# A change to a kernel

A Trainium2 kernel in raw Bass. Each change is traced through the code before it is run; then its result is given, and at the end why.

## The inputs

From the reference program:

~~~python
kernel_name = 'mk_perceiver_d1_seqx_r2_e246e9'
~~~

The reference program's inputs, by name, type and shape:

~~~text
x: float32 [8, 64, 512]
ctx_1024: float32 [8, 1601, 512]
L0_xattn_Wq: float32 [512, 512]
L0_xattn_bq: float32 [512]
L0_xattn_Wk: float32 [512, 512]
L0_xattn_bk: float32 [512]
L0_xattn_Wv: float32 [512, 512]
L0_xattn_bv: float32 [512]
L0_xattn_Wo: float32 [512, 512]
L0_xattn_bo: float32 [512]
L0_attn_Wk: float32 [512, 64]
L0_attn_Wv: float32 [512, 64]
L0_attn_Wq: float32 [8, 512, 64]
L0_attn_Wp: float32 [512, 512]
L0_attn_bp: float32 [512]
L0_ffn_rW: float32 [512, 8]
L0_ffn_rb: float32 [8]
L0_ffn_W1: float32 [8, 512, 2048]
L0_ffn_b1: float32 [8, 2048]
L0_ffn_W2: float32 [8, 2048, 512]
L0_ffn_b2: float32 [8, 512]
L0_ffn_sW1: float32 [2, 512, 2048]
L0_ffn_sb1: float32 [2, 2048]
L0_ffn_sW2: float32 [2, 2048, 512]
L0_ffn_sb2: float32 [2, 512]
~~~

## The kernel

This version passes the check below. Parts that the changes do not touch are left out, as marked.

~~~python
from contextlib import ExitStack
import concourse.bass as bass
from concourse import mybir
F32 = mybir.dt.float32
F32R = mybir.dt.float32r
BF16 = mybir.dt.bfloat16
U32 = mybir.dt.uint32
I32 = mybir.dt.int32
ALU = mybir.AluOpType
ACT = mybir.ActivationFunctionType
AX = mybir.AxisListType
P = 128
D = 512
NB = 8
NQ = 64
SKV = 1601
PARTS = [(0, 256), (256, 256), (512, 256), (768, 256), (1024, 256), (1280, 321)]
NPT = len(PARTS)
WID = 322
EPS = 1e-5
XSCALE = float(32) ** -0.5
ASCALE = float(512) ** -0.5
NE = 8
HID = 2048
NPART = NPT * NB
# ... lines 26 to 32 stand in the diff
NDIR = 7
NSLOT = NCH + 2 * NSH + 1
ROUTE = NCH + 15
PLACE = ROUTE + 2
STEPS = ((0, "w"), (2, "turn"), (3, "q"), (4, "kv"), (5, "sc"), (8, "pt"), (11, "pr"), (13, "t3"), (14, "g"))
LAST_TILE = (0, 1, 2, 3, 4, 5, 5, 6, 7, 8, 8, 9, 10, 11, 12)
def first(i):
    return PER * (i // NPT) + 2 * (i % NPT)
def chunks_of(i):
    return 3 if i % NPT == NPT - 1 else 2
def width(i):
    return PARTS[i % NPT][1]
def chunk(n):
    b, r = divmod(n, PER)
    q = min(r // 2, NPT - 1)
    k = r - 2 * q
    return b * NPT + q, k, min(P, PARTS[q][1] - k * P)
def key_groups(slot):
    early, late = [], []
    for i in range(1, NPART):
        f = first(i - 1)
        if chunks_of(i - 1) == 2:
            early += [(i, 0)] * (slot == f) + [(i, 2)] * (slot == f + 1)
            late += [(i, 1)] * (slot == f) + [(i, 3)] * (slot == f + 1)
        else:
            early += [(i, 0)] * (slot == f) + [(i, 2)] * (slot == f + 1) + [(i, 3)] * (slot == f + 2)
            late += [(i, 1)] * (slot == f)
    return early, late
def ending(slot, lag):
    b, r = divmod(slot - (PER - 1) - lag, PER)
    return b if r == 0 and 0 <= b < NB else None
def finished(slot):
    den, nrm = [], []
    for b in range(NB):
        lag = slot - PER * b - (PER - 1)
        last = b == NB - 1
# ... lines 69 to 72 left out
            nrm.append((b, 2, 2))
    return den, nrm
def normalised_by(b):
    return 6 * b + (3 if b == NB - 1 else 6)
# ... lines 77 to 93 stand in the diff
        early, late = key_groups(n)
        for d, what in STEPS:
            if tile(n, d) is not None:
                uses.append((what, tile(n, d)))
# ... lines 98 to 104 left out
def build(nc, x, ctx0, ctx1, ctx2, ctx3, ctx4, ctx5, wq, bq, wk, bk, wv, bv, wo, bo, ak, av, aq, ap_, abp, rw, rb,
          w1, b1, w2, b2, out):
    ctxs = [ctx0, ctx1, ctx2, ctx3, ctx4, ctx5]
    st = ExitStack()
# ... lines 109 to 117 stand in the diff
        epsb = sb("epsb", [P, 1])
        xres = sb("xres", [P, 4, D])
        xn = sb("xn", [P, 4, D])
        xT = sb("xT", [P, 4, D])
# ... lines 122 to 129 left out
        bot = sb("bot", [P, D])
        bpt = sb("bpt", [P, D])
# ... lines 132 to 137 left out
        b2t = sb("b2t", [10, D])
        akt = sb("akt", [P, 4, 128])
        avt = sb("avt", [P, 4, 128])
        xa = sb("xa", [P, D])
        xaT = sb("xaT", [P, 4, P])
        sm = sb("sm", [P, D])
# ... lines 144 to 181 left out
        def sb1(name, shape, dt=F32):
            return part1.enter_context(nc.sbuf_tensor(name, shape, dt))
        wkh = sb1("wkh", [P, 4, D], F32R)
        wkl = sb1("wkl", [P, 4, D], F32R)
        wvh = sb1("wvh", [P, 4, D], F32R)
        wvl = sb1("wvl", [P, 4, D], F32R)
        cxh = sb1("cxh", [P, 2, 4, WID], F32R)
        cxl = sb1("cxl", [P, 2, 4, WID], F32R)
        ctxt = sb1("ctxt", [P, 4 * WID])
        kk = sb1("kk", [P, 2, 4, WID])
        va = sb1("va", [P, VR, D])
# ... lines 193 to 199 stand in the diff
        wkt = tt[:, 0:2, :].rearrange("p a (c n) -> p (a c) n", c=2)
        wvt = qc
        dacc = xn[:, :, :].rearrange("p (a c) n -> p a (c n)", a=2)
        cU = xT[:, 0, :].rearrange("p (a g q) -> p a g q", a=2, g=4)
# ... lines 204 to 206 left out
        wsh1, wsl1 = sb("wsh1", [P, 2048], F32R), sb("wsl1", [P, 2048], F32R)
        wsh2, wsl2 = sb("wsh2", [P, 2048], F32R), sb("wsl2", [P, 2048], F32R)
        xBh = sb("xBh", [P, 4, 256], F32R)
        xBl = sb("xBl", [P, 4, 256], F32R)
        hh = sb("hh", [P, 4, D], F32R)
        hl = sb("hl", [P, 4, D], F32R)
        sb("pad0", [P, 312])
        xr = sb("xr", [P, 2, D])
        GT = sb("GT", [P, 2, D], F32R)
        late_ring = [sb(f"ring{i}", [P, 2048]) for i in range(5, 8)]
        sb("pad1", [P, 32])
        ring = [sb(f"ring{i}", [P, 2048]) for i in range(3)] + early_ring + late_ring
        wsh, wsl = [sb("wsh0", [P, 2048], F32R), wsh1, wsh2], [sb("wsl0", [P, 2048], F32R), wsl1, wsl2]
        hr = sb("hr", [P, 2, D])
        iota512 = sb("iota512", [P, D])
        xh, xl = (xAh, xBh), (xAl, xBl)
        hg = hr
        hTh = hh[:, :, :].rearrange("p a (b k) -> p (a b) k", b=4)
        hTl = hl[:, :, :].rearrange("p a (b k) -> p (a b) k", b=4)
        yh = xAh[:, 0:2, :].rearrange("p b k -> p (b k)")
        yl = xAl[:, 0:2, :].rearrange("p b k -> p (b k)")
# ... lines 228 to 231 left out
        xrows = nc.dram_tensor("xrows", (4 * P, D), F32, kind="Internal").ap()
        table = nc.dram_tensor("table", (NBLK * P, 3), F32, kind="Internal").ap()
        yrows = nc.dram_tensor("yrows", (2 * 4 * P + NBLK * P, D), F32, kind="Internal").ap()
        names = (
# ... lines 236 to 247 stand in the diff
        b1_in = [st.enter_context(nc.semaphore(f"b1_{k}_in")) for k in range(NBLK)]
# ... lines 249 to 257 stand in the diff
            return 32 + 8 * k + 4 * kind + q
        def unit_split(m):
            return m if m < 32 else unit_routed(*divmod(m - 32, 4), 1)
        def slot(n):
            return n % NR
        def ring_value(n):
            return 16 * (n // NR + 1)
# ... lines 265 to 273 stand in the diff
        def wait_rows(e, l, t):
            if t < 3:
                e.wait_ge(s["xa_pool"], 2 * t + l)
            else:
                e.wait_ge(s["xa_dve"], l)
        def sync(e):
            def load_ctx(i):
                n = width(i)
                e.dma_start(ctxt[:, 0:4 * n], ctxs[i % NPT][i // NPT]).then_inc(s["ctx_in"], 16)
# ... lines 283 to 289 left out
            for dst, src in ((bqt[:], bq), (bvt[:], bv), (bot[:], bo), (bpt[:], abp), (rbt[:], rb), (rwt[:], rw),
                             (b1s[:, 0, :], b1[8]), (b1s[:, 1, :], b1[9]), (b2t[:], b2), (akt[:], ak), (avt[:], av)):
                e.dma_start(dst, src).then_inc(s["small_in"], 16)
            def store_rows(t):
                wait_rows(e, 2, t)
                e.dma_start(xrows[P * t:P * t + P, :], xa[:]).then_inc(s["rows_in"], 16)
            def load_shared(n):
                e_, r = divmod(n % 16, 8)
                q, kind = divmod(r, 2)
                e.dma_start(ring[slot(n)][:], (w1, w2)[kind][8 + e_, q]).then_inc(ring_in[slot(n)], 16)
            e.wait_ge(s["cl_dve"], 1)
            load_ctx(1)
            e.wait_ge(s["cl_pool"], 1)
# ... lines 303 to 305 left out
            for n in range(NCH):
                for i in range(3, NPART):
                    if first(i - 2) - 2 == n:
                        e.wait_ge(s["cl_pool"], i - 1)
                        load_ctx(i)
                if n == 3:
# ... lines 312 to 314 left out
                    e.wait_ge(s["k2_pool"], 1)
# ... lines 316 to 318 left out
                if n == NCH - 12:
# ... lines 320 to 333 left out
                if tile(n, 12) is not None:
                    store_rows(tile(n, 12))
            def wait_slot(n):
# ... lines 337 to 339 left out
                else:
                    k, r = divmod(m - 32, 8)
                    kind, q = divmod(r, 4)
# ... lines 343 to 347 left out
            for n in range(3, 5):
                load_shared(n)
            e.wait_ge(s["p_pe"], NCH)
            e.wait_ge(s["da_pool"], NCH)
            for n in range(5, 8):
                load_shared(n)
            store_rows(2)
            for n in range(8, 32):
                if n == 23:
                    store_rows(3)
                if n == 11:
                    e.wait_ge(s["wo_pe"], 4)
                    e.dma_start(wqt[:], aq).then_inc(s["aq_in"], 16)
# ... lines 361 to 367 left out
            def load_block(k):
                ex = e.value_load(kint[0:1, k:k + 1], min_val=0, max_val=7)
                e.dma_start(b1r[:, k, :], b1[ex]).then_inc(b1_in[k], 16)
                for kind in (0, 1):
                    for q in range(4):
                        n = unit_routed(k, q, kind)
                        wait_slot(n)
                        e.dma_start(ring[slot(n)][:], (w1, w2)[kind][ex, q]).then_inc(ring_in[slot(n)], 16)
# ... lines 376 to 392 left out
        def pool(e):
            e.memset(ident[:], 0.0).then_inc(s["const_pool"], 1)
            e.wait_ge(s["const_pool"], 1)
            e.affine_select(out=ident[:], in_=ident[:], compare_op=ALU.not_equal, fill=1.0, base=0,
                            pattern=[[-1, P]], channel_multiplier=1).then_inc(s["const_pool"], 1)
            e.wait_ge(s["const_pool"], 2)
            e.memset(mask[:], 0.0).then_inc(s["mask_pool"], 1)
            e.wait_ge(s["mask_pool"], 1)
            e.affine_select(out=mask[0:64, :], in_=mask[0:64, :], compare_op=ALU.is_ge, fill=-1e30, base=0,
                            pattern=[[-1, 64]], channel_multiplier=1).then_inc(s["mask_pool"], 1)
            e.wait_ge(s["mask_pool"], 2)
            e.affine_select(out=mask[64:128, :], in_=mask[64:128, :], compare_op=ALU.is_ge, fill=-1e30, base=0,
                            pattern=[[-1, 64]], channel_multiplier=1).then_inc(s["mask_pool"], 1)
            e.wait_ge(s["mask_pool"], 3)
            e.memset(tri[:], 1.0).then_inc(s["iota_pool"], 1)
            e.wait_ge(s["iota_pool"], 1)
            e.affine_select(out=tri[:], in_=tri[:], compare_op=ALU.is_ge, fill=0.0, base=-1, pattern=[[1, P]],
                            channel_multiplier=-1).then_inc(s["iota_pool"], 1)
            e.wait_ge(s["iota_pool"], 2)
            e.iota(iotai[:, 0:P], pattern=[[1, P]], base=0, channel_multiplier=0).then_inc(s["iota_pool"], 1)
            e.wait_ge(s["iota_pool"], 3)
            e.iota(iotai[:, P:P + 120], pattern=[[1, 15], [0, 8]], base=0,
                   channel_multiplier=0).then_inc(s["iota_pool"], 1)
            e.wait_ge(s["iota_pool"], 4)
            e.iota(toki[:], pattern=[[P, 4]], base=0, channel_multiplier=1).then_inc(s["iota_pool"], 1)
            e.wait_ge(s["iota_pool"], 5)
# ... lines 419 to 425 stand in the diff
                e.wait_ge(s["ch_act"], i + 1)
                e.tensor_tensor(lo, src, hi.bitcast(F32), ALU.subtract).then_inc(s["cl_pool"], 1)
            def sums(n):
                kn, w, y = chunk(n)[2], n % TR, (n // PER) % 2
                e.wait_ge(s["f_dve"], 2 * n + 2)
                if n:
                    e.wait_ge(s["da_pool"], n)
                if n % PER == 0:
                    if n >= 2 * PER:
                        e.wait_ge(s["d_pe"], n // PER - 1)
                    else:
                        e.wait_ge(s["q_pe"], 4)
                    e.tensor_copy(dacc[0:kn, y, :], tt[0:kn, w, :]).then_inc(s["da_pool"], 1)
                else:
                    e.tensor_tensor(dacc[0:kn, y, :], dacc[0:kn, y, :], tt[0:kn, w, :],
                                    ALU.add).then_inc(s["da_pool"], 1)
            def biased(t):
                wait_rows(e, 1, t)
                e.tensor_tensor(xres[:, t, :], xres[:, t, :], bpt[:], ALU.add).then_inc(s["bp_pool"], 1)
            def rows(l, t):
                e.wait_ge(s["rstd_act"], 2 * norm(l, t) + 2)
                if l == 1 and t:
                    e.wait_ge(s["rows_in"], 16 * t)
                e.tensor_scalar(xa[:], xres[:, t, :], mv[:, t, 0:1], rstd[:, t:t + 1], ALU.subtract,
                                ALU.mult).then_inc(s["xa_pool"], 1)
            def attention_scaled(t):
                e.wait_ge(s["nrm_dve"], t + 1)
                e.tensor_tensor(smv, smv, rs[:].unsqueeze(2).to_broadcast([P, 8, 64]), ALU.mult).then_inc(s["nm_pool"], 1)
            def split_lo(t):
                c = slice(P * (t % 2), P * (t % 2) + P)
                e.wait_ge(s["xh_act"], t + 1)
                e.tensor_tensor(xl[t // 2][:, :, c], xaT[:], xh[t // 2][:, :, c].bitcast(F32),
                                ALU.subtract).then_inc(s["xl_pool"], 1)
            e.memset(K2[:], 0.0).then_inc(s["k2_pool"], 1)
# ... lines 460 to 478 left out
            e.iota(iotaw, pattern=[[1, D]], base=0, channel_multiplier=0).then_inc(s["wide_pool"], 1)
# ... lines 480 to 515 left out
        def pe(e):
# ... lines 517 to 524 left out
            def first_keys():
                n = width(0)
                for h in range(2):
                    for x_, (a, b) in enumerate(((0, 0), (1, 0), (0, 1))):
                        if (h, x_) == (0, 0):
                            e.wait_ge(s["wkh_act"], 1)
                            e.wait_ge(s["ch_act"], 1)
                        elif x_ == 0:
                            e.wait_ge(s["wkh_act"], 2)
                        elif x_ == 1:
                            e.wait_ge(s["wkl_dve"], h + 1)
                        elif h == 0:
# ... lines 537 to 544 left out
            def keys(i, g):
                u, n = i % 2, width(i)
                n += n % 2
                dst = take("k", i, g)
                if g == 0:
                    e.wait_ge(s["ch_act"], i + 1)
                    e.wait_ge(s["cl_pool"], i)
                for c in range(4):
                    for x_, (a, b) in enumerate(three):
                        m = e.matmul(dst[:, 0:n], (wkh, wkl)[a][:, c, g * P:(g + 1) * P], (cxh, cxl)[b][:, u, c, 0:n],
                                     start=(c == 0 and x_ == 0), stop=(c == 3 and x_ == 2))
                m.then_inc(s["k_pe"], 1)
            def values(n):
                i, k, kn = chunk(n)
                u = i % 2
                dst = take("v", n)
                if n == 0:
                    e.wait_ge(s["wvl_dve"], 1)
                for c in range(4):
                    for x_, (a, b) in enumerate(three):
                        m = e.matmul(dst[0:kn, :], (cxh, cxl)[a][:, u, c, k * P:k * P + kn], (wvh, wvl)[b][:, c, :],
                                     start=(c == 0 and x_ == 0), stop=(c == 3 and x_ == 2))
# ... lines 567 to 588 stand in the diff
                e.wait_ge(s["proj_read"], use["v", n] + 1)
                e.wait_ge(s["f_dve"], 2 * n + 2)
                if head and b >= 2:
                    e.wait_ge(s["cr_dve"], normalised_by(b - 2))
                for g in range(4):
# ... lines 594 to 611 stand in the diff
                if t == 3:
                    warm(30, dst)
                e.wait_ge(s["cr_dve"], normalised_by(2 * t + 1))
                e.wait_ge(s["wo_in"], 16 * (t + 1))
                for kk in range(4):
                    m = e.matmul(dst[:], cT[:, kk, :], wot[:, kk, :], start=(kk == 0), stop=(kk == 3))
                m.then_inc(s["wo_pe"], 1)
            def turn(t, dst):
                e.wait_ge(s["xn_dve"], t + 1)
                for c in range(4):
                    m = e.transpose(dst[:, c * P:(c + 1) * P], xn[:, t, c * P:(c + 1) * P], ident[:])
                m.then_inc(s["xt_pe"], 1)
            def gate(t):
                dst = take("g", t)
                e.wait_ge(s["proj_read"], use["t3", t] + 1)
                for c in range(4):
                    m = e.matmul(dst[:, 0:8], xaT[:, c, :], rwt[:, c, :], start=(c == 0), stop=(c == 3))
                m.then_inc(s["gate_pe"], 1)
            def turn_third(t):
                dst = take("t3", t)
                wait_rows(e, 2, t)
                for c in range(4):
                    m = e.transpose(dst[:, c * P:(c + 1) * P], xa[:, c * P:(c + 1) * P], ident[:])
                m.then_inc(s["t3_pe"], 1)
            def turn_rows(t):
                dst = take("turn", t)
                wait_rows(e, 1, t)
                for c in range(4):
                    m = e.transpose(dst[:, c * P:(c + 1) * P], xa[:, c * P:(c + 1) * P], ident[:])
                m.then_inc(s["xa_pe"], 1)
            def self_queries(t):
                dst = take("q", t)
# ... lines 644 to 650 left out
            def self_keys(t):
                dst = take("kv", t)
# ... lines 653 to 659 left out
            def self_scores(t):
                dst = take("sc", t)[:].rearrange("p (r m b s) -> p r m b s", r=2, m=2, b=2)
                e.wait_ge(s["proj_read"], use["kv", t] + 1)
                for b in range(2):
                    for mp in range(2):
                        c0 = 256 * b + 128 * mp
# ... lines 666 to 668 left out
            def turn_attention(t):
                dst = take("pt", t)
                if t < 3:
                    e.wait_ge(s["nm_pool"], t + 1)
                else:
                    e.wait_ge(s["nrm_dve"], 5)
                for hp in range(4):
                    m = e.transpose(dst[:, P * hp:P * hp + P], sm[:, P * hp:P * hp + P], ident[:])
                m.then_inc(s["pt_pe"], 1)
            def attended(t, b):
                dst = take("o", t, b)
                r = slice(64 * b, 64 * b + 64)
                e.wait_ge(s["proj_read"], use["pt", t] + 1)
                e.matmul(dst[:], V2[r, :], pT[r, :], start=True, stop=True).then_inc(s["o_pe"], 1)
            def self_output(t):
                dst = take("pr", t)
                e.wait_ge(s["proj_read"], use["o", t, 1] + 1)
                e.wait_ge(s["ap_in"], 16 * (t + 1))
                for hp in range(4):
                    m = e.matmul(dst[:], oT[:, P * hp:P * hp + P], wqt[:, hp, :], start=(hp == 0), stop=(hp == 3))
                m.then_inc(s["pr_pe"], 1)
            e.wait_ge(s["ones_dve"], 1)
            warm(60, bank[7])
            first_keys()
            e.wait_ge(s["const_pool"], 2)
            for t in range(4):
                turn(t, bank[(2, 3, 6, 7)[t]])
            e.wait_ge(s["wq_in"], 16)
            e.wait_ge(s["xt_act"], 2)
            e.wait_ge(s["xt_dve"], 2)
            for g in range(4):
                dst = bank[(6, 7, 2, 3)[g]]
                for c in range(4):
                    m = e.matmul(dst[:], wqt[:, c, g * P:(g + 1) * P], xT[:, c, :], start=(c == 0), stop=(c == 3))
# ... lines 703 to 705 left out
            def shared_up(s_):
                p, r = divmod(s_, NSH)
                un = unit_shared(s_, 0)
                if s_ % 2 == 0:
# ... lines 710 to 723 stand in the diff
                            m = e.matmul(dst, w_[un % 3][:, 512 * c + col:512 * c + col + 128], x_[p][:, c, :],
                                         start=(k_ == 0), stop=(k_ == 11))
                            k_ += 1
                m.then_inc(s["hu_pe"], 1)
            def shared_down(s_):
                p, r = divmod(s_, NSH)
                un = unit_shared(s_, 1)
                if s_ % 2 == 0:
                    e.wait_ge(s["wl_dve"], un + 1)
                e.wait_ge(s["hd_dve"], 2 * s_ + 2)
                if s_ == 0:
                    e.wait_ge(s["f_dve"], 2 * NCH)
                elif s_ == NSH:
                    e.wait_ge(s["cr_dve"], normalised_by(NB - 1))
                for i in range(2):
                    for t in range(2):
                        c0 = 256 * i + P * t
                        for k_, (h_, w_) in enumerate(((hh, wsh), (hh, wsl), (hl, wsh))):
                            m = e.matmul(bank[4 + 2 * p + t][:], h_[:, s_ % 4, c0:c0 + P],
                                         w_[un % 3][:, 512 * (2 * (s_ % 2) + i):512 * (2 * (s_ % 2) + i) + 512],
                                         start=(r == 0 and i == 0 and k_ == 0), stop=True, skip_group_check=True)
                m.then_inc(s["dn_pe"], 1)
            def positions():
                e.wait_ge(s["rt_dve"], RT_SEL8)
                e.wait_ge(s["proj_read"], len(uses))
                for t in range(4):
                    for t_ in range(t + 1):
                        e.matmul(bank[0][:, 8 * t:8 * t + 8], (tri if t_ == t else ones)[:], sel8[:, t_, :],
                                 start=(t_ == 0), stop=(t_ == t))
                for t_ in range(4):
                    m = e.matmul(bank[0][:, 32:40], ones[:], sel8[:, t_, :], start=(t_ == 0), stop=(t_ == 3))
# ... lines 755 to 760 left out
            def output_biases():
                e.wait_ge(s["wT_act"], 1)
                for t in range(4):
                    m = e.matmul(bank[4 + t][:], wT[:, P * t:P * t + P], b2t[:], start=False, stop=True,
                                 skip_group_check=True)
                m.then_inc(s["b2_pe"], 1)
            def turn_fetched(k):
# ... lines 768 to 770 left out
                elif k == 1:
                    e.wait_ge(s["ge_act"], 2 * NSH)
                else:
                    e.wait_ge(s["xg_dve"], k)
                for c in range(4):
                    m = e.transpose(bank[3 if k else 1][:, P * c:P * c + P], xr[:, k % 2, P * c:P * c + P], ident[:])
                m.then_inc(s["tg_pe"], 1)
            for n in range(NSLOT):
# ... lines 779 to 791 left out
                if tile(n, 11) is not None:
                    self_output(tile(n, 11))
                if tile(n, 13) is not None:
# ... lines 795 to 815 stand in the diff
                    turn_weights()
                if n == PLACE + 10:
                    turn_fetched(0)
                if n > NCH:
                    shared_down(n - NCH - 1)
# ... lines 821 to 824 left out
            def scattered():
                for t in range(4):
                    for x_, y_ in enumerate((yh, yl)):
                        m = e.matmul(bank[4 + t][:], GT[:, 0, P * t:P * t + P], y_, start=False, stop=True,
                                     skip_group_check=True)
                m.then_inc(s["sc_pe"], 1)
            def routed(k):
                y = k % 2
                for q in range(4):
# ... lines 834 to 842 left out
                    e.wait_ge(ring_in[slot(un)], ring_value(un))
                    if q == 0:
                        e.wait_ge(s["xg_dve"], k + 1)
                    for jj in range(4):
                        for c in range(4):
                            m = e.matmul(bank[q % 2][:, P * jj:P * jj + P],
# ... lines 849 to 853 left out
                if k == 0:
                    e.wait_ge(s["ge_act"], 2 * NSH)
                elif k <= NDIR:
                    e.wait_ge(s["yh_act"], k)
                for q in range(4):
# ... lines 859 to 861 left out
                    for jj in range(4):
                        j = 4 * q + jj
                        for x_, (h_, w_) in enumerate(((hTh, wsh), (hTh, wsl), (hTl, wsh))):
                            m = e.matmul(bank[2][:], h_[:, j, :], w_[r_ % 3][:, 512 * jj:512 * jj + 512],
# ... lines 866 to 878 left out
        def act(e):
            def context_hi(i):
                src, hi, lo = ctx_views(i)
                e.wait_ge(s["ctx_in"], 16 * (i + 1))
                if i == 0:
                    e.wait_ge(s["pad_dve"], 4)
                if i >= 2:
# ... lines 886 to 899 stand in the diff
                e.wait_ge(s["rstd_act"], 2 * norm(l, t) + 1)
                e.activation(rstd[:, t:t + 1], sd[:, t:t + 1], ACT.Exp, scale=-0.5).then_inc(s["rstd_act"], 1)
            def turned(t, src):
                e.wait_ge(s["xt_pe"], t + 1)
                e.copy(xT[:, :, t * P:(t + 1) * P],
                       src[:].rearrange("p (c k) -> p c k", c=4)).then_inc(s["xt_act"], 1)
# ... lines 906 to 908 left out
                    m = e.activation(smv[:, a, :], smv[:, a, :], ACT.Exp, bias=mx[:, a:a + 1],
                                     accum_out=rs[:, a:a + 1])
                m.then_inc(s["exp_act"], 1)
            def split_hi(t):
                e.wait_ge(s["proj_read"], use["t3", t] + 1)
                if t == 2:
                    e.wait_ge(s["d_pe"], NB)
                e.copy(xh[t // 2][:, :, P * (t % 2):P * (t % 2) + P], xaT[:]).then_inc(s["xh_act"], 1)
            def weights_hi(m):
                un = unit_split(m)
                e.wait_ge(ring_in[slot(un)], ring_value(un))
                if m == 1:
                    e.wait_ge(s["v_pe"], NCH)
                wait_weights(e, m)
                e.copy(wsh[m % 3][:], ring[slot(un)][:]).then_inc(s["wh_act"], 1)
            def gelu(s_):
                e.wait_ge(s["hu_pe"], s_ + 1)
# ... lines 926 to 932 stand in the diff
            e.wait_ge(s["wk_in"], 16)
            e.copy(wkh[:, 0:2, :], wkt[:, 0:2, :]).then_inc(s["wkh_act"], 1)
            context_hi(0)
            e.wait_ge(s["wk2_in"], 16)
            e.copy(wkh[:, 2:4, :], wkt[:, 2:4, :]).then_inc(s["wkh_act"], 1)
# ... lines 938 to 940 left out
            turned(0, bank[2])
            turned(2, bank[6])
            e.wait_ge(s["wv_in"], 16)
            e.copy(wvh[:], wvt[:]).then_inc(s["wvh_act"], 1)
            context_hi(1)
            e.wait_ge(s["bqs_dve"], 1)
            e.wait_ge(s["wvl_dve"], 1)
            for g in range(4):
# ... lines 949 to 980 stand in the diff
                    if tile(n, 5 + half) is not None and tile(n, 5 + half) < 3:
                        exponentials(tile(n, 5 + half), half)
                if tile(n, 11) is not None:
# ... lines 984 to 986 left out
                if n == NCH - 4:
                    weights_hi(0)
                if n == NCH - 1:
                    weights_hi(1)
                if NCH <= n < NCH + 2 * NSH:
                    gelu(n - NCH)
                    if n == NCH:
                        weights_hi(2)
                    elif n - NCH + 2 < 32:
                        weights_hi(n - NCH + 2)
# ... lines 997 to 1002 left out
                if n == PLACE + 2:
                    e.wait_ge(s["wt_pe"], 1)
                    e.copy(wT, bank[1][0:10, :]).then_inc(s["wT_act"], 1)
            e.wait_ge(s["rt_dve"], RT_INT)
            blocks = e.value_load(kint[0:1, 15:16], min_val=0, max_val=NBLK)
            def routed(k):
                y = k % 2
                for q in range(4):
# ... lines 1011 to 1018 left out
                    for jj in range(4):
                        j = 4 * q + jj
                        m = e.activation(hg[:, q % 2, P * jj:P * jj + P], bank[q % 2][:, P * jj:P * jj + P], ACT.Gelu,
# ... lines 1022 to 1027 left out
                elif 2 <= k <= NDIR + 1:
# ... lines 1029 to 1031 left out
                e.activation(yr[:, y, :] if k < NDIR else yh, bank[2][:], ACT.Identity, scale=tab[:, k, 1:2]).then_inc(s["yh_act"], 1)
# ... lines 1033 to 1048 left out
        def vector(e):
            def keys(i, g):
                u, n = i % 2, width(i)
                e.wait_ge(s["k_pe"], 4 * i + g + 1)
# ... lines 1053 to 1059 stand in the diff
                kn = chunk(n)[2]
                e.wait_ge(s["v_pe"], n + 1)
                if n >= VR:
# ... lines 1063 to 1072 stand in the diff
                e.bn_aggr(mv[:, t, :], stats[:, t, :]).then_inc(s["bn_dve"], 1)
            def rows(l, t):
                e.wait_ge(s["rstd_act"], 2 * norm(l, t) + 2)
                if l == 1:
# ... lines 1077 to 1083 left out
            def rows_turned(t):
                e.wait_ge(s["xa_pe"], t + 1)
                e.wait_ge(s["xl_pool"], t)
# ... lines 1087 to 1091 left out
            def self_keys(t):
                src = pj[use["kv", t] % 2]
                e.wait_ge(s["kv_pe"], t + 1)
                if t == 0:
                    e.wait_ge(s["k2_pool"], 1)
# ... lines 1097 to 1100 left out
            def masked(t):
                if t == 0:
                    e.wait_ge(s["mask_pool"], 3)
                e.wait_ge(s["s2_pe"], t + 1)
                e.scalar_tensor_tensor(smv, pj[use["sc", t] % 2][:].rearrange("p (a s) -> p a s", s=64), ASCALE,
                                       mask[:].unsqueeze(1).to_broadcast([P, 8, 64]), ALU.mult,
                                       ALU.add).then_inc(s["proj_read"], 1)
                e.wait_ge(s["proj_read"], use["sc", t] + 1)
# ... lines 1109 to 1129 left out
            def self_output(t):
                e.wait_ge(s["pr_pe"], t + 1)
                e.wait_ge(s["bp_pool"], t + 1)
                e.tensor_tensor(xres[:, t, :], pj[use["pr", t] % 2][:], xres[:, t, :],
                                ALU.add).then_inc(s["proj_read"], 1)
# ... lines 1135 to 1142 left out
            def gated(t):
                e.wait_ge(s["gate_pe"], t + 1)
                e.tensor_tensor(gates[:, t, :], pj[use["g", t] % 2][:, 0:8], rbt[:], ALU.add).then_inc(s["proj_read"], 1)
# ... lines 1146 to 1149 left out
            def hidden(s_):
                e.wait_ge(s["ge_act"], s_ + 1)
                if s_ >= 4:
                    e.wait_ge(s["dn_pe"], s_ - 3)
                elif s_ == 0:
                    e.wait_ge(s["p_pe"], NCH)
                e.tensor_scalar(hh[:, s_ % 4, :], hr[:, s_ % 2, :], 0.5, None, ALU.mult).then_inc(s["hd_dve"], 1)
                e.wait_ge(s["hd_dve"], 2 * s_ + 1)
                e.scalar_tensor_tensor(hl[:, s_ % 4, :], hr[:, s_ % 2, :], 0.5, hh[:, s_ % 4, :].bitcast(F32), ALU.mult,
                                       ALU.subtract).then_inc(s["hd_dve"], 1)
            def denominators(b):
                e.wait_ge(s["d_pe"], b + 1)
                if b:
                    e.wait_ge(s["cr_dve"], normalised_by(b - 1))
                e.tensor_copy(rden, pj[use["d", b] % 2][:, 0:256]).then_inc(s["proj_read"], 1)
            def normalised(b, g, n):
                y, c0 = b % 2, 6 * b + 3 * (g // 2)
# ... lines 1167 to 1169 left out
                e.wait_ge(s["p_pe"], PER * b + PER)
                e.reciprocal(rd, rd).then_inc(s["cr_dve"], 1)
                e.wait_ge(s["cr_dve"], c0 + 1)
# ... lines 1173 to 1175 left out
                e.tensor_tensor(cU[:, y, gs, :], sums[:, gs, :], rd, ALU.mult).then_inc(s["cr_dve"], 1)
                e.wait_ge(s["cr_dve"], c0 + 2)
                e.tensor_tensor(cT[:, gs, 64 * y:64 * y + 64], cU[:, y, gs, :], bvt[:, gs, :],
                                ALU.add).then_inc(s["cr_dve"], 1)
            def output(t):
                e.wait_ge(s["wo_pe"], t + 1)
                e.tensor_tensor(xres[:, t, :], pj[use["w", t] % 2][:], xres[:, t, :],
                                ALU.add).then_inc(s["proj_read"], 1)
            e.memset(ones[:], 1.0).then_inc(s["ones_dve"], 1)
            for t_ in (cxh, cxl):
                for u in range(2):
                    e.memset(t_[:, u, :, 321:322].bitcast(F32), 0.0).then_inc(s["pad_dve"], 1)
            e.memset(epsb[:], EPS).then_inc(s["eps_dve"], 1)
            src, hi, lo = ctx_views(0)
            for c in range(2):
                e.wait_ge(s["wkh_act"], c + 1)
                e.tensor_tensor(wkl[:, 2 * c:2 * c + 2, :], wkt[:, 2 * c:2 * c + 2, :],
                                wkh[:, 2 * c:2 * c + 2, :].bitcast(F32), ALU.subtract).then_inc(s["wkl_dve"], 1)
                if c == 0:
                    e.wait_ge(s["ch_act"], 1)
# ... lines 1196 to 1206 left out
            e.wait_ge(s["wvh_act"], 1)
# ... lines 1208 to 1210 left out
            for t in range(4):
                e.tensor_tensor(xres[:, t, :], xres[:, t, :], bot[:], ALU.add).then_inc(s["xr_dve"], 1)
            e.wait_ge(s["iota_pool"], 6)
# ... lines 1214 to 1276 left out
            def listed():
                e.wait_ge(s["tab_in"], 16)
                step(e.tensor_copy(tabi[:], tab[:, :, 0:3:2].rearrange("p k c -> p c k")))
                e.wait_ge(s["wide_pool"], 1)
                e.wait_ge(s["pr_pe"], 4)
                e.tensor_copy(iota512[:], iotaw).then_inc(s["wide_dve"], 1)
                e.wait_ge(s["wide_dve"], 1)
            def added(t, src):
                e.tensor_tensor(xres[:, t, :], xres[:, t, :], src, ALU.add).then_inc(s["add_dve"], 1)
            def selection(k):
                if k > NDIR:
                    e.wait_ge(s["sc_pe"], k - NDIR)
                e.tensor_scalar(GT[:, 0, :], iota512[:], tab[:, k, 0:1], None, ALU.is_equal).then_inc(s["gt_dve"], 1)
            def fetched(k):
# ... lines 1291 to 1294 left out
                e.tensor_copy(xg[:, y, :, :],
                              bank[3 if k else 1][:].rearrange("p (c k) -> p c k", c=4)).then_inc(s["xg_dve"], 1)
            for n in range(NSLOT):
# ... lines 1298 to 1336 left out
                    for b in range(2):
                        attended(tile(n, 9), b)
                for b in finished(n)[0]:
# ... lines 1340 to 1350 stand in the diff
                    weights_split(0)
                if n == NCH - 1:
                    weights_split(1)
                if NCH <= n < NCH + 2 * NSH:
                    hidden(n - NCH)
                    if n - NCH + 2 < 32:
                        weights_split(n - NCH + 2)
# ... lines 1358 to 1410 left out
            for t in range(4):
                e.tensor_tensor(xres[:, t, :], bank[4 + t][:], xres[:, t, :], ALU.add).then_inc(s["sum_dve"], 1)
# ... lines 1413 to 1461 left out
~~~

## The check

Each version is built for the chip and then run in the instruction-level simulator with its race detector on. The run must end, and the outputs must be finite and agree with the reference within bounds. A version can fail by a data race, a semaphore race, a deadlock, NaN or inf, wrong values, a read of memory that it has not written, or a refusal by the build. The simulator fills memory that was never written with NaN and refuses most reads of bytes that still belong to an earlier tile.

## Change 1, to the kernel above

~~~diff
--- before.py
+++ after.py
@@ -26,7 +26,7 @@
 PER = 13
 NCH = PER * NB
 VR = 3
-TR = 3
+TR = 4
 NR = 8
 NBLK = 15
 NSH = 16
@@ -77,17 +77,29 @@
 def slot_of(t, d):
     if t == 3:
         return NCH + 2 + LAST_TILE[d]
-    if t == 2 and d >= 12:
-        return NCH + d - 12
-    return 2 * PER * t + 2 * PER + 5 + (9 if d == 10 else d)
+    if t == 2 and d == 14:
+        return NCH
+    return 2 * PER * t + 2 * PER + 6 + (9 if d == 10 else d)
 def tile(slot, d):
     return next((t for t in range(4) if slot_of(t, d) == slot), None)
 def norm(l, t):
     return t if l == 0 else 4 + 2 * t + l - 1
 def values_in(slot):
-    if slot + 2 < NCH - 2:
+    if slot + 2 < NCH - 3:
         return slot + 2
-    return slot + 1 if NCH - 2 <= slot + 1 < NCH else None
+    return slot if NCH - 3 <= slot < NCH else None
+def group(slot):
+    if not 0 <= slot < NCH or slot % PER % 2:
+        return ()
+    return (slot, slot + 1) if slot % PER < PER - 1 else (slot,)
+def group_of(n):
+    return group(n) or group(n - 1)
+def group_before(slot):
+    if slot == NCH:
+        return group(NCH - 1)
+    if not group(slot) or slot == 0:
+        return ()
+    return group(slot - 2) or group(slot - 1)
 def projections():
     uses = [("k", 0, g) for g in range(4)] + [("v", 0), ("v", 1)]
     for n in range(NSLOT):
@@ -109,9 +121,10 @@
     with st:
         def sb(name, shape, dt=F32):
             return st.enter_context(nc.sbuf_tensor(name, shape, dt))
-        bank = [st.enter_context(nc.psum_tensor(f"bank{i}", [P, 512], F32)) for i in range(4)]
-        po = st.enter_context(nc.psum_tensor("po", [P, 2048], F32))
-        bank += [po[:, 512 * i:512 * i + 512] for i in range(4)]
+        bank = [st.enter_context(nc.psum_tensor(f"bank{i}", [P, 512], F32)) for i in range(2)]
+        sc = st.enter_context(nc.psum_tensor("sc", [P, 4, 512], F32))
+        bank += [sc[:, i, :] for i in range(4)]
+        bank += [st.enter_context(nc.psum_tensor(f"bank{i}", [P, 512], F32)) for i in range(6, 8)]
         ident = sb("ident", [P, P])
         mask = sb("mask", [P, 64])
         iota8 = sb("iota8", [P, 8])
@@ -193,7 +206,6 @@
         wqt = sb1("wqt", [P, 4, D])
         wot = wqt
         qc = sb1("qc", [P, 4, D])
-        qb = sb1("qb", [P, 2, 4, P])
         tt = sb1("tt", [P, TR, 1024])
         unit = sb1("unit", [P, 32])
         part1.close()
@@ -236,12 +248,12 @@
             "wk_in wk2_in wv_in wq_in wo_in aq_in ap_in x_in bk_in small_in ctx_in rows_in zero_in table_in tab_in even_in odd_in even_out odd_out yz_in y_in out_in "
             "k_pe v_pe s_pe p_pe d_pe wo_pe xt_pe q_pe xa_pe q2_pe kv_pe s2_pe pt_pe o_pe pr_pe t3_pe gate_pe pos_pe wt_pe tg_pe "
             "b2_pe hu_pe dn_pe ru_pe rd_pe sc_pe end_pe "
-            "wkh_act wvh_act ch_act t_act ln_act ex_act qb_act rstd_act xt_act q_act "
+            "wkh_act wvh_act ch_act t_act ln_act ex_act rstd_act xt_act q_act "
             "exp_act xh_act gap_act wT_act ge_act wh_act rg_act yh_act "
             "pad_dve eps_dve iota_dve ones_dve wkl_dve wvl_dve cl_dve bqs_dve xr_dve proj_read f_dve "
             "cr_dve bn_dve xn_dve xa_dve xt_dve sm_dve nrm_dve xl_dve rt_dve hd_dve "
             "zero_dve wide_dve wl_dve xg_dve gt_dve rh_dve yl_dve add_dve last_dve sum_dve "
-            "const_pool mask_pool iota_pool qz_pool unit_pool cl_pool da_pool k2_pool bp_pool wide_pool xa_pool nm_pool xl_pool"
+            "const_pool mask_pool iota_pool unit_pool cl_pool da_pool k2_pool bp_pool wide_pool xa_pool nm_pool xl_pool"
         ).split()
         s = {n: st.enter_context(nc.semaphore(n)) for n in names}
         ring_in = [st.enter_context(nc.semaphore(f"ring{i}_in")) for i in range(NR)]
@@ -249,9 +261,10 @@
         pj = [bank[0], bank[1]]
         uses = projections()
         use = {u: n for n, u in enumerate(uses)}
-        scb = (bank[2:4], bank[4:6])
         pob = bank[6:8]
         three = ((0, 0), (0, 1), (1, 0))
+        def up_bank(s_):
+            return bank[2 + s_ % 2] if s_ else bank[6]
         def unit_shared(s_, kind):
             return 2 * (s_ // 2) + kind
         def unit_routed(k, q, kind):
@@ -265,9 +278,11 @@
         def key_bank(i, g):
             return pj[use["k", i, g] % 2] if i else bank[(0, 1, 4, 5)[g]]
         RT_DIFF, RT_SEL8, RT_W, RT_INT, RT_POS, RT_PAY, RT_TAB = 9, 13, 20, 36, 38, 46, 47
-        def weights_of(buffer, g, h):
-            c0 = 512 * (h // 2) + 128 * g + 64 * (h % 2)
-            return buffer[:, c0:c0 + 64]
+        def score_read(n, kn, hb):
+            c0 = 256 * (n - group_of(n)[0])
+            return sc[0:kn, 2 * hb:2 * hb + 2, c0:c0 + 256]
+        def weights_view(n, kn, hb):
+            return tt[0:kn, n % TR, 512 * hb:512 * hb + 512].rearrange("p (h c) -> p h c", h=2)
         def ctx_views(i):
             n, u = width(i), i % 2
             return (ctxt[:, 0:4 * n].rearrange("p (c k) -> p c k", c=4), cxh[:, u, :, 0:n], cxl[:, u, :, 0:n])
@@ -419,7 +434,6 @@
             e.iota(iotai[:, 248:248 + NBLK], pattern=[[1, NBLK]], base=2 * 4 * P,
                    channel_multiplier=NBLK).then_inc(s["iota_pool"], 1)
             e.wait_ge(s["iota_pool"], 6)
-            e.memset(qb[:], 0.0).then_inc(s["qz_pool"], 1)
             e.memset(unit[:], 1.0).then_inc(s["unit_pool"], 1)
             def context_lo(i):
                 src, hi, lo = ctx_views(i)
@@ -567,22 +581,19 @@
                 m.then_inc(s["v_pe"], 1)
             def scores(n):
                 i, k, kn = chunk(n)
-                u, b = i % 2, i // NPT
-                if n % PER == 0:
-                    e.wait_ge(s["qb_act"], 4 * b + 4)
+                u, b, c0 = i % 2, i // NPT, 256 * (n - group_of(n)[0])
                 if n >= 2:
-                    e.wait_ge(s["f_dve"], 2 * (n - 2) + 2)
+                    e.wait_ge(s["f_dve"], 2 * group_of(n)[0])
                 else:
                     e.wait_ge(s["q_act"], 4)
                 for g in range(4):
                     if k == 0:
                         e.wait_ge(s["proj_read"], use["k", i, g] + 1)
-                    for j in range(2):
-                        r = slice(64 * j, 64 * j + 64)
-                        m = e.matmul(scb[n % 2][j][0:kn, P * g:P * g + P], kk[r, u, g, k * P:k * P + kn],
-                                     qb[r, b % 2, g, :], start=True, stop=True)
-                        if g == 3:
-                            m.then_inc(s["s_pe"], 1)
+                    for h in range(4):
+                        r = slice(32 * h, 32 * h + 32)
+                        m = e.matmul(sc[0:kn, h, c0 + 64 * g:c0 + 64 * g + 64], kk[r, u, g, k * P:k * P + kn],
+                                     qc[r, g, 64 * b:64 * b + 64], start=True, stop=True)
+                m.then_inc(s["s_pe"], 1)
             def weighted(n):
                 kn, b = chunk(n)[2], n // PER
                 head, tail = n % PER == 0, n % PER == PER - 1
@@ -594,18 +605,17 @@
                     for h in range(4):
                         m = e.matmul(pob[b % 2][32 * h:32 * h + 32, 64 * g:64 * g + 64],
                                      va[0:kn, n % VR, P * g + 32 * h:P * g + 32 * h + 32],
-                                     weights_of(tt[0:kn, n % TR, :], g, h), start=(head and g == 0),
-                                     stop=(tail and g == 3), skip_group_check=True)
+                                     tt[0:kn, n % TR, 256 * h + 64 * g:256 * h + 64 * g + 64],
+                                     start=(head and g == 0), stop=(tail and g == 3), skip_group_check=True)
                 m.then_inc(s["p_pe"], 1)
             def denominators(b):
                 dst = take("d", b)
                 e.wait_ge(s["da_pool"], PER * b + PER)
                 if b == 0:
                     e.wait_ge(s["unit_pool"], 1)
-                dv = dacc[:, b % 2, :].rearrange("p (j g e q) -> p j g e q", j=2, g=4, e=2)
                 for h in range(4):
-                    m = e.matmul(dst[32 * h:32 * h + 32, 0:256], unit[:], dv[:, h // 2, :, h % 2, :], start=True,
-                                 stop=True)
+                    m = e.matmul(dst[32 * h:32 * h + 32, 0:256], unit[:], dacc[:, b % 2, 256 * h:256 * h + 256],
+                                 start=True, stop=True)
                 m.then_inc(s["d_pe"], 1)
             def output(t):
                 dst = take("w", t)
@@ -710,14 +720,16 @@
                     e.wait_ge(s["wl_dve"], un + 1)
                 if s_ >= 2:
                     e.wait_ge(s["ge_act"], s_ - 1)
+                elif s_ == 1:
+                    e.wait_ge(s["f_dve"], 2 * NCH)
                 else:
-                    e.wait_ge(s["f_dve"], 2 * (NCH - 1))
+                    e.wait_ge(s["cr_dve"], normalised_by(NB - 2))
                 if r == 0:
                     e.wait_ge(s["xl_pool"], 2 + p)
                     if p == 1:
                         e.wait_ge(s["xl_dve"], 1)
                 for i in range(2):
-                    dst, k_ = bank[2 + s_ % 2][:, 256 * i:256 * i + 256], 0
+                    dst, k_ = up_bank(s_)[:, 256 * i:256 * i + 256], 0
                     col = 256 * (s_ % 2) + 128 * i
                     for c in range(4):
                         for w_, x_ in ((wsh, xh), (wsh, xl), (wsl, xh)):
@@ -795,21 +807,23 @@
                     turn_third(tile(n, 13))
                 if tile(n, 14) is not None:
                     gate(tile(n, 14))
-                if n < NCH:
-                    scores(n)
+                for m in group(n):
+                    scores(m)
                 if tile(n, 9) is not None:
                     for b in range(2):
                         attended(tile(n, 9), b)
-                if NCH <= n < NCH + 2 * NSH:
+                for m in group_before(n):
+                    weighted(m)
+                if NCH < n < NCH + 2 * NSH:
                     shared_up(n - NCH)
-                if 1 <= n < NCH + 1:
-                    weighted(n - 1)
                 for b in finished(n)[0]:
                     denominators(b)
                 for i, g in early + late:
                     keys(i, g)
                 if values_in(n) is not None:
                     values(values_in(n))
+                if n == NCH - 2:
+                    shared_up(0)
                 if n == PLACE:
                     positions()
                 if n == PLACE + 2:
@@ -886,14 +900,6 @@
                     e.wait_ge(s["k_pe"], 4 * (i - 2) + 4)
                     e.wait_ge(s["v_pe"], first(i - 2) + chunks_of(i - 2))
                 e.copy(hi, src).then_inc(s["ch_act"], 1)
-            def queries(b, h):
-                r, c0 = slice(32 * h, 32 * h + 32), 64 * (h % 2)
-                if b == 0 and h == 0:
-                    e.wait_ge(s["q_act"], 4)
-                    e.wait_ge(s["qz_pool"], 1)
-                if b >= 2 and h == 0:
-                    e.wait_ge(s["s_pe"], 2 * PER * (b - 1))
-                e.copy(qb[r, b % 2, :, c0:c0 + 64], qc[r, :, 64 * b:64 * b + 64]).then_inc(s["qb_act"], 1)
             def root(l, t):
                 e.wait_ge(s["bn_dve"], 2 * norm(l, t) + 2)
                 e.activation(sd[:, t:t + 1], mv[:, t, 1:2], ACT.Ln, bias=epsb[:, 0:1]).then_inc(s["rstd_act"], 1)
@@ -926,7 +932,7 @@
                 if s_ >= 2:
                     e.wait_ge(s["hd_dve"], 2 * (s_ - 2) + 2)
                 for i in range(2):
-                    m = e.activation(hr[:, s_ % 2, 256 * i:256 * i + 256], bank[2 + s_ % 2][:, 256 * i:256 * i + 256],
+                    m = e.activation(hr[:, s_ % 2, 256 * i:256 * i + 256], up_bank(s_)[:, 256 * i:256 * i + 256],
                                      ACT.Gelu, bias=b1s[:, s_ % NSH // 8, 2 * (s_ % 8) + i:2 * (s_ % 8) + i + 1])
                 m.then_inc(s["ge_act"], 1)
             e.preload_act_table_set("natural_log_exp_and_others")
@@ -949,32 +955,29 @@
                 e.wait_ge(s["q_pe"], g + 1)
                 e.activation(qc[:, g, :], bank[(6, 7, 2, 3)[g]][:], ACT.Identity, bias=bqs[:, g:g + 1],
                              scale=XSCALE).then_inc(s["q_act"], 1)
-            for h in range(4):
-                queries(0, h)
             for n in range(NSLOT):
-                if n < NCH:
-                    w, kn = n % TR, chunk(n)[2]
-                    if n >= TR:
-                        e.wait_ge(s["da_pool"], n - TR + 1)
-                        e.wait_ge(s["p_pe"], n - TR + 1)
+                for m in group(n):
+                    kn = chunk(m)[2]
+                    if m >= TR:
+                        e.wait_ge(s["da_pool"], m - TR + 1)
+                        e.wait_ge(s["p_pe"], m - TR + 1)
+                    e.wait_ge(s["s_pe"], group(n)[-1] + 1)
                     for hb in range(2):
-                        e.wait_ge(s["s_pe"], 2 * n + hb + 1)
-                        e.activation(tt[0:kn, w, 512 * hb:512 * hb + 512], scb[n % 2][hb][0:kn, :], ACT.Relu,
+                        e.activation(weights_view(m, kn, hb), score_read(m, kn, hb), ACT.Relu,
                                      scale=-1.0).then_inc(s["t_act"], 1)
+                for m in group(n):
+                    w, kn = m % TR, chunk(m)[2]
                     for hb in range(2):
                         r = slice(512 * hb, 512 * hb + 512)
-                        e.wait_ge(s["t_act"], 2 * n + hb + 1)
+                        e.wait_ge(s["t_act"], 2 * m + hb + 1)
                         e.activation(tt[0:kn, w, r], tt[0:kn, w, r], ACT.Ln, bias=1.0).then_inc(s["ln_act"], 1)
                     for hb in range(2):
                         r = slice(512 * hb, 512 * hb + 512)
-                        e.wait_ge(s["ln_act"], 2 * n + hb + 1)
+                        e.wait_ge(s["ln_act"], 2 * m + hb + 1)
                         e.activation(tt[0:kn, w, r], tt[0:kn, w, r], ACT.Exp, scale=-1.0).then_inc(s["ex_act"], 1)
                 for i in range(2, NPART):
                     if first(i - 1) - 2 == n:
                         context_hi(i)
-                b, h = divmod(n + 5, PER)
-                if 0 < b < NB and h < 4:
-                    queries(b, h)
                 if tile(n, 0) is not None:
                     root(1, tile(n, 0))
                 for half in range(2):
@@ -1053,7 +1056,7 @@
                 if i == 0 and g == 0:
                     e.wait_ge(s["bk_in"], 16)
                 if i >= 2 and g == 0:
-                    e.wait_ge(s["s_pe"], 2 * (first(i - 2) + chunks_of(i - 2)))
+                    e.wait_ge(s["s_pe"], first(i - 2) + chunks_of(i - 2))
                 e.tensor_scalar(kk[:, u, g, 0:n], key_bank(i, g)[:, 0:n], bkt[:, g:g + 1], None,
                                 ALU.add).then_inc(s["proj_read"], 1)
             def values(n):
@@ -1063,10 +1066,9 @@
                     e.wait_ge(s["p_pe"], n - VR + 1)
                 e.tensor_copy(va[0:kn, n % VR, :], pj[use["v", n] % 2][0:kn, :]).then_inc(s["proj_read"], 1)
             def weights(n, hb):
-                kn, w, r = chunk(n)[2], n % TR, slice(512 * hb, 512 * hb + 512)
+                kn, t_ = chunk(n)[2], weights_view(n, chunk(n)[2], hb)
                 e.wait_ge(s["ex_act"], 2 * n + hb + 1)
-                e.scalar_tensor_tensor(tt[0:kn, w, r], scb[n % 2][hb][0:kn, :], 0.0, tt[0:kn, w, r], ALU.max,
-                                       ALU.add).then_inc(s["f_dve"], 1)
+                e.scalar_tensor_tensor(t_, score_read(n, kn, hb), 0.0, t_, ALU.max, ALU.add).then_inc(s["f_dve"], 1)
             def stats_of(l, t):
                 e.bn_stats(stats[:, t, :], xres[:, t, :]).then_inc(s["bn_dve"], 1)
                 e.wait_ge(s["bn_dve"], 2 * norm(l, t) + 1)
@@ -1340,11 +1342,14 @@
                     denominators(b)
                 for i, g in early:
                     keys(i, g)
-                if n < NCH:
-                    weights(n, 0)
-                    weights(n, 1)
+                for m in group(n)[:1]:
+                    weights(m, 0)
+                    weights(m, 1)
                 for i, g in late:
                     keys(i, g)
+                for m in group(n)[1:]:
+                    weights(m, 0)
+                    weights(m, 1)
                 for b, g, m in finished(n)[1]:
                     normalised(b, g, m)
                 if n == NCH - 4:
~~~

### Trace

1. The diff, in order.
- `TR` goes 3 to 4, so `tt` has four slots.
- `slot_of` starts tiles 0 to 2 one slot later (`+ 6`). `values_in` changes only its tail. New `group`, `group_of` and `group_before` pair the chunks.
- PSUM: `sc` is [P,4,512] and serves as banks 2 to 5. Banks 0, 1, 6 and 7 are single.
- `qb`, `qb_act`, `qz_pool` and `queries` go.
- `up_bank`, `score_read` and `weights_view` are new.
- `scores` uses 32-row matmuls straight from `qc`, with one `s_pe` per chunk. `weighted` and `denominators` use the new column order.
- `shared_up` has new waits, and its first call moves to slot NCH-2.
- The PE, ACT and DVE loops run by group. DVE `keys` waits on the rescaled `s_pe`.

2. Space. `qb` was 2*4*128*4 = 4096 bytes per partition, and the fourth `tt` slot is 1024*4 = 4096 bytes. The sum is unchanged. PSUM is 2+4+2 = 8 banks.

3. Groups. PER is 13, so batch 0 gives (0,1), (2,3) ... (10,11), (12), and batch 1 starts (13,14). `group_before(13)`: `group(11)` is empty, so `group(12)` = (12,). `group_before(104)` = `group(103)` = (103,), since 103 % 13 = 12. Each chunk is weighted exactly once. `group_before` is empty at odd offsets, so nothing is weighted there.

4. Score operands. For head h the rows are 32h to 32h+31 of `kk` and `qc`, and the output is `sc[0:kn, h, ...]`, bank 2+h. Do two row tiles meet in one bank? No: each row tile h has its own bank, and the Trainium skill's PSUM page says that different row tiles cannot access the same bank at the same time. The second chunk's `start=True` clears bits in the same bank, not data, and these matmuls do not accumulate. `qc` is covered by `q_act >= 4` at n < 2, earlier in the PE queue than every later score. That closes.

5. Could PE write scores while ACT or DVE reads them? `scores(n)` waits `f_dve >= 2 * group_of(n)[0]`, so for 2 and 3 the value is 4, both weights of chunks 0 and 1. ACT waits `s_pe >= group(n)[-1] + 1`, after both chunks are written. DVE waits `ex_act`, and those Exps sit behind all of the group's Relus in ACT's FIFO queue. The engines take turns.

6. `tt` reuse. For m = 4, ACT waits `da_pool >= 1` and `p_pe >= 1`; for m = 5, 2 and 2. `weighted(0)` and `weighted(1)` run at PE slot 2, and ACT needs them at slot 4. `weights_view` of hb covers columns 512hb to 512hb+511 as h, g, q; `weighted` reads 256h+64g and `denominators` reads 256h, which matches.

7. Keys. DVE waits `s_pe >= first(i-2) + chunks_of(i-2)`, one count per chunk, and `scores` now increments once per chunk. For i = 2 that is 2, reached at slot 0. Part starts are even offsets, so no group asks for the next part's keys early.

8. `va` has VR = 3 slots and did not grow. DVE `values(n)` does `e.wait_ge(s["p_pe"], n - VR + 1)`. At slot s PE issues `values(s+2)`, whose copy needs `p_pe >= s`, that is `weighted(s-1)`. At an even offset s that is weighted in the same slot, before `values`. At an odd offset s the chunk s-1 heads group (s-1, s), which is weighted only at slot s+1. So the copy of an odd slot's values stays blocked until PE is well into the next slot. Does PE need that copy before it gets to `weighted` there?

9. What PE issues before `weighted` in a slot: tile steps, `scores`, `attended`, then `for m in group_before(n): weighted(m)`. A single `take` between is harmless: there are two banks, `pj = [bank[0], bank[1]]`, so it needs only the use before the values copy. Ordinary slot pair 3 and 4: `values(5)` waits `p_pe >= 3`, `weighted(2)` is at slot 4, and `scores(4)` needs `f_dve >= 8`, given by DVE at slot 2. That closes.

10. `attended` takes twice: `take("o", t, 0)` and `take("o", t, 1)`. Its slot for t = 0 is 2*13 + 6 + 9 = 41, and 41 % 13 = 2, an even offset. For t = 1 it is 67 and for t = 2 it is 93, both offset 2. So the two takes stand just ahead of the group's `weighted`.

11. Slots 40 and 41 by hand. 40 % 13 = 1: no group, and `group_before(40)` is empty. PE issues `pt` (d = 8), keys (i,2) and (i,3), then `values(42)`. Let its use number be U. At slot 41 no entry of `STEPS` matches d = 9 or 10, so the next uses are `o` with b = 0 at U+1 and b = 1 at U+2. U+2 has the parity of U, so it is the bank holding the values of chunk 42. The body of `take` is left out, but the bank is the one the DVE copy `va[0:kn, 42 % 3, :]` reads through `pj[use["v", n] % 2]`, so the second `attended` must wait for `proj_read` to count that copy.

12. That copy waits `p_pe >= 42 - 3 + 1 = 40`, which is `weighted(39)`. `va` slot 42 % 3 = 0 is also 39 % 3 = 0, so the wait is real. `group_before(41)` = `group(39)` = (39, 40), since 39 % 13 = 0. At PE slot 41 `weighted(39)` stands after both `attended` calls. `p_pe` before it is 39. PE waits for DVE's copy of chunk 42, and DVE waits for PE's `weighted(39)`.

13. Could another order escape this? The printed PE loop fixes `values(42)` at slot 40, `attended` next and `weighted` after it; `projections` walks slots in the same order. DVE cannot pass its own wait, and `p_pe` has no other increment shown. Before the change `weighted(n - 1)` ran every slot, so slot 39's values needed a chunk weighted at slot 39, ahead of `attended` at 40. The grouping and the shift to 41 remove that slack.

14. Tail. `shared_up(0)` writes bank 6 at slot 102 and waits `normalised_by(6)`, the last even batch to use that bank. `shared_up(1)` waits `f_dve >= 208`. Both are later than slot 41.

15. Weighing: operands, space, PSUM sharing and column layout close. The cycle at slot 41 does not depend on timing: PE's second `attended` take, DVE's copy of chunk 42, and `weighted(39)`. The reservation is the omitted body of `take` and the omitted lines of `projections`. The forecast is a hang.

Verdict before the run: it deadlocks (chance of passing: 10 in 100).

### Result

The version deadlocked.

~~~text
DeadlockException: Deadlock detected!
simulate(): machine quiescent with 10 timeline(s) still parked — deadlock:
  Core 0: PE waits for DVE, DVE waits for PE.
  The program has branches, so an instruction said to be still to come may never run.
  Core 0: PE is stuck at I-3378 (EventSemaphore, just before kernel.py:692): proj_read (Sem175) is 130 and must be >= 131. DVE I-12341 (TensorCopy, kernel.py:1067) would add 1, but DVE is stuck at it; 217 more instructions would add to it.
  Core 0: DVE is stuck at I-12341 (TensorCopy, kernel.py:1067): p_pe (Sem125) is 39 and must be >= 40. PE I-3398 (Matmult, kernel.py:606) would add 1, but comes 18 instructions after I-3378, where PE is stuck; 64 more instructions would add to it.
  Core 0: ACT is stuck at I-14849 (EventSemaphore, just before kernel.py:966): p_pe (Sem125) is 39 and must be >= 40. PE I-3398 (Matmult, kernel.py:606) would add 1, but comes 18 instructions after I-3378, where PE is stuck; 64 more instructions would add to it.
  Core 0: PL is stuck at I-16875 (EventSemaphore, just before kernel.py:454): f_dve (Sem176) is 82 and must be >= 84. DVE I-12355 (TensorScalarPtr, kernel.py:1071) would add 1, but comes 9 instructions after I-1234
~~~

## Trying a fix

Steps 10 to 12 found it: PE wants proj_read 131 from DVE's copy of chunk 42, while DVE wants p_pe 40 from weighted(39), behind attended. A repair must issue the group's weighted first; one loop move also covers slots 67 and 93.

~~~diff
--- before.py
+++ after.py
@@ -810,9 +810,9 @@
                 for m in group(n):
                     scores(m)
+                for m in group_before(n):
+                    weighted(m)
                 if tile(n, 9) is not None:
                     for b in range(2):
                         attended(tile(n, 9), b)
-                for m in group_before(n):
-                    weighted(m)
                 if NCH < n < NCH + 2 * NSH:
                     shared_up(n - NCH)
~~~

At slot 41 weighted(39) and weighted(40) need value copies older than chunk 42 and f_dve up to 82, which the message shows reached. Then p_pe passes 40 and the copy runs before the second attended. weighted takes no projection bank, so the use order and all counts stay. The risk is a second fault after slot 41, above all in the tail, where shared_up(0) and the last values were moved and several DVE lines are left out. Chance of passing: 80 in 100.

The patched version failed with a data race.

~~~text
RaceCondition: Single-core race (core 0)
WRITE(xrows) without proper synchronization with prior op WRITE(xrows) that updates rows_in to 48, but this WRITE only waited on rows_in >= 32. Both are SDMA packets (numbered per (queue, engine) ring, over the whole run, in the order their producers registered them): prior is packets on HWDGE queue of SP (qSPDynamicHW) engines 0,1,2,3,4,5,6,7,8,9,10,11,12,13,14,15 (#82 on engine 0); current is packets on HWDGE queue of SP (qSPDynamicHW) engines 0,1,2,3,4,5,6,7,8,9,10,11,12,13,14,15 (#88 on engine 0): same ring (engine 0), but no packet from #82 up to (not including) #88 carries DMB or WB, and [cut]
[cut]
~~~

### A second try, on top of the first

The first fault is gone: the second call stands behind SP's wait for p_pe at NCH, so weighted(103) ran. A fault it hid now shows. The message, cut after "[cut]", sets a WRITE(xrows) that waited rows_in >= 32 against an earlier one that raises it to 48. Change 1 drops the d >= 12 rule of slot_of, so slot_of(2, 12) goes from 104 to 52 + 26 + 6 + 12 = 96. SP's range(NCH) loop now calls store_rows(2), the third store, 3 * 16 = 48. The old explicit store_rows(2) after loads 3 to 7 repeats it; five loads fit #82 to #88. Both write xrows 256 to 383 unordered. This repair leaves one store; keeping the loop's keeps the earlier tile, so the explicit line goes. store_rows(3), at slot 118, stays.

~~~diff
--- before.py
+++ after.py
@@ -367,5 +367,4 @@
             for n in range(5, 8):
                 load_shared(n)
-            store_rows(2)
             for n in range(8, 32):
                 if n == 23:
~~~

Each tile is then stored once, by the loop for tiles 0 to 2 and by the explicit call for tile 3, so rows_in ends at 64 and its count of 48 again stands for tile 2. The loop's store already waits xa_pool >= 6, which the run reached. What remains open is the tail: left-out Pool lines may carry a similar explicit tile 2 call, and the fourth tt slot lies where qb was, under later tensors. Chance of passing: 77 in 100.

The patched version passed the check.

The run confirms both hunks together; neither was run on a chip. The patch cures both faults; `attended` for tiles 0 to 2 now stands behind its group's `weighted`. Corrections: "must issue the group's weighted first" is too strong, since a larger `VR` also lowers the copy's target; "at slot 118" is wrong, since `slot_of(3, 12)` is 116 (106 + 10) and SP issues `store_rows(3)` at `n == 23` of its load loop, not at a slot; "the fourth tt slot lies where qb was" is false: the first `tt` slot takes those bytes.

## Why change 1 failed

A wait in an in-order queue must not need work that stands behind it in the same queue. The PE loop's order and the ring target `n - VR + 1` give that rule here. The old kernel ran `weighted(n - 1)` every slot, so `values(41)`, issued at slot 39, needed only `weighted(38)`, already issued there. A chip would hang too, since the Trainium skill names unsatisfiable semaphore waits as a cause of hangs (not run).

The second fault has its own rule: a loop call and an explicit call share the work only while the loop's range leaves out what the explicit one does. `d >= 12` had kept tile 2 at slot NCH, outside SP's `range(NCH)`. Two writes of the same bytes are not ordered by sharing a ring, and no wait on the first store's completion stands between these two on SP; the extra increment of 16 would let `rows_in` reach 64 before tile 3 is stored.

The trace in hindsight. The forecast of a hang was right, and steps 11 and 12 decided it. Slots 41, 67 and 93 are all offset 2, so the same pattern would have returned for tiles 1 and 2.

Step 11's `take` wait rested on a left-out body, and step 13 on the partly printed `projections`. The first result settles both doubts in substance: PE did park on a `proj_read` count that the values copy would add, before `weighted(39)`.

The trace missed the second fault. Step 1 noted that `slot_of` starts tiles 0 to 2 later, but did not recount tile 2 at d = 12, which moves from slot 104 to 96 and so into SP's loop, while the explicit `store_rows(2)` stayed. The deadlock at slot 41 hid it.

What steps 4 to 7 and 14 say of the operands, `tt` reuse and the tail was not settled by the first result, which stopped too early. It agrees with the pass of the patched version.

To carry over. When per-chunk work is regrouped to run every second slot, recount every ring that the delayed step frees (here `va` with `VR` slots and `tt` with `TR` slots) against each wait on shared banks that now stands ahead of that step, at the slots where extra bank uses fall. When a step's slot crosses a loop's bound, look for the explicit call that did its work outside the loop.
